# A change to a kernel

A Trainium2 kernel in Tile for eight cores. Each change is traced through the code before it is run; then its result is given, and at the end why.

## The inputs

From the reference program:

~~~python
kernel_name = 'mk_seq_preln_d1_jaxref_r4_06a885'
_drawn_inputs = setup_float32
def setup_float32(seed: int=0):
    np.random.seed(seed)
    _w = jnp.asarray
    def _L0_attn_setup():
        import jax, jax.numpy as jnp
        import numpy as np
        D_MODEL = 256
        H = 4
        DK = 128
        DV = 64
        EPS = 1e-05
        SCALE = DK ** (-0.5)
        def _delta_rule(q, k, v, beta):
            b = q.shape[0]
            qt = jnp.moveaxis(q, 1, 0)
            kt = jnp.moveaxis(k, 1, 0)
            vt = jnp.moveaxis(v, 1, 0)
            bt = jnp.moveaxis(beta, 1, 0)
            S0 = jnp.zeros((b, H, DK, DV), q.dtype)
            def step(S, inp):
                q_t, k_t, v_t, b_t = inp
                pred = jnp.einsum('bhk,bhkv->bhv', k_t, S)
                delta = (v_t - pred) * b_t[..., None]
                S = S + k_t[..., :, None] * delta[..., None, :]
                o_t = jnp.einsum('bhk,bhkv->bhv', q_t, S)
                return (S, o_t)
            _, o = jax.lax.scan(step, S0, (qt, kt, vt, bt))
            return jnp.moveaxis(o, 0, 1)
        key = jax.random.key(0)
        ks = jax.random.split(key, 8)
        w = lambda k, i, o: jax.random.normal(k, (i, o), jnp.float32) * 2.0 ** (-2.5) * (6.0 / (i + o)) ** 0.5 * 2
        return {'x': jax.random.normal(ks[0], (2, 1024, D_MODEL), jnp.float32), 'Wq': w(ks[1], D_MODEL, H * DK), 'Wk': w(ks[2], D_MODEL, H * DK), 'Wv': w(ks[3], D_MODEL, H * DV), 'Wb': w(ks[4], D_MODEL, H), 'Wg': w(ks[5], D_MODEL, H * DV), 'Wo': w(ks[6], H * DV, D_MODEL), 'norm_w': jnp.ones((DV,), jnp.float32)}
    _L0_attn_in = _L0_attn_setup()
    def _L0_ffn_setup():
        import jax, jax.numpy as jnp
        import numpy as np
        B, S, D, E, K = (4, 512, 256, 8, 2)
        H = 4 * D
        key = jax.random.key(0)
        k0, k1, k2, k3 = jax.random.split(key, 4)
        x = jax.random.normal(k0, (B, S, D), dtype=jnp.float32)
        router_w = jax.random.normal(k1, (E, D), dtype=jnp.float32) * 0.02
        w1 = jax.random.normal(k2, (E, H, D), dtype=jnp.float32) * 0.02
        w2 = jax.random.normal(k3, (E, D, H), dtype=jnp.float32) * 0.02
        return {'x': x, 'router_w': router_w, 'w1': w1, 'w2': w2}
    _L0_ffn_in = _L0_ffn_setup()
    _d = {'L0_attn_x': _L0_attn_in['x'], 'L0_attn_Wq': _L0_attn_in['Wq'], 'L0_attn_Wk': _L0_attn_in['Wk'], 'L0_attn_Wv': _L0_attn_in['Wv'], 'L0_attn_Wb': _L0_attn_in['Wb'], 'L0_attn_Wg': _L0_attn_in['Wg'], 'L0_attn_Wo': _L0_attn_in['Wo'], 'L0_attn_norm_w': _L0_attn_in['norm_w'], 'L0_ffn_router_w': _L0_ffn_in['router_w'], 'L0_ffn_w1': _L0_ffn_in['w1'], 'L0_ffn_w2': _L0_ffn_in['w2']}
    _x0 = _d['L0_attn_x']
    _d['L0_attn_x'] = jax.random.normal(jax.random.fold_in(jax.random.key(0), 1), (8, 512, 256), dtype=_x0.dtype)
    del _x0
    return _d
def setup_float32(seed=0):
    import zlib
    import numpy as np
    out = dict(_drawn_inputs(seed))
    spreads = {'L0_attn_norm_w': (1.0, 0.2)}
    factors = {}
    for name, (base, spread) in spreads.items():
        noise = np.random.default_rng([zlib.crc32(name.encode()), seed]).standard_normal(out[name].shape)
        drawn = base * np.exp(spread * noise) if base else spread * noise
        out[name] = jnp.asarray(drawn.astype(out[name].dtype))
    for name, factor in factors.items():
        out[name] = (out[name] * factor).astype(out[name].dtype)
    return out
def setup_inputs():
    return {k: jnp.asarray(v).astype(jnp.bfloat16) for k, v in setup_float32(0).items()}
~~~

## The kernel

This version passes the check below. Parts that the changes do not touch are left out, as marked.

~~~python
import numpy as np
import concourse.bass as bass
import concourse.tile as tile
from concourse import mybir
from concourse.kernels.custom_comms.operand import DstId, remote_transfer
from concourse.libnrt import PhysicalAddress, get_dma_mask_from_physical, logical_to_physical_core_id
BF = mybir.dt.bfloat16
F32 = mybir.dt.float32
F16 = mybir.dt.float16
U16 = mybir.dt.uint16
U32 = mybir.dt.uint32
I32 = mybir.dt.int32
ACT = mybir.ActivationFunctionType
OP = mybir.AluOpType
AX = mybir.AxisListType
H, DK, DV, E, CAP = 4, 128, 64, 8, 96
NCH = 4
NS = E * CAP // 128
NHF = 2
NXI = 4
NARM = 256
NEX = 3
S0 = NEX * CAP // 128
def input_shard_spec():
    return {"L0_attn_x": (("core_a", "core_b", "hbm"), None, None)}
class Sched:
    def __init__(self, banks):
        self.free = {}
        self.done = {}
        self.banks = [(0.0, b) for b in banks]
        self.ready = []
        self.parked = {}
        self.seq = 0
        self.now = 0.0
    def add(self, gen, prio=0.0, t=0.0, lag=0.0):
        self.ready.append([t, prio, self.seq, gen, None, 0, lag])
        self.seq += 1
    def sig(self, key, extra=0.0):
        self.done[key] = self.now + extra
    def give(self, bank):
        self.banks.append((self.now, bank))
        self.cur[5] = 0
    def start(self, g):
        t, req = g[0], g[4]
        if req is None:
            return t, None
        kind = req[0]
        if kind == "wait":
            for k in req[1]:
                if k not in self.done:
                    return None, None
                t = max(t, self.done[k])
            return t, None
        if kind in ("bank", "PEB"):
            if len(self.banks) <= (2 if g[1] >= 1 else 0):
                return None, None
            b = min(self.banks)
            t = max(t, b[0])
            return (t if kind == "bank" else max(t, self.free.get("PE", 0.0))), b
        if kind == "any":
            best = None
            for e, d in req[1].items():
                s = max(t, self.free.get(e, 0.0))
                if best is None or s + d < best[0]:
                    best = (s + d, s, e, d)
            return best[1], best
        return max(t, self.free.get(kind, 0.0)), None
    slack = .08
    def pe(self, t):
        return 1.0 if t < 16.0 else .65
    def engine(self, req, x):
        if req is None or req[0] in ("wait", "bank"):
            return None, 0.0
        if req[0] == "any":
            return x[2], x[3]
        return ("PE" if req[0] == "PEB" else req[0]), req[1]
    def run(self):
        while self.ready:
            cand = []
            for g in self.ready:
                s, x = self.start(g)
                if s is None:
                    continue
                e, d = self.engine(g[4], x)
                p = min(g[1], 0.0) if g[5] else g[1]
                cand.append(((max(s, g[0] + p) + g[6], g[1], g[2]), g, s, x, e, d))
            assert cand, "stuck"
            best = min(cand, key=lambda c: c[0])
            if best[4]:
                fit = [h for h in cand if h[4] == best[4] and h[2] + h[5] <= best[2] + self.slack]
                if fit:
                    best = min(fit, key=lambda c: c[0])
            _, g, s, x, _, _ = best
            req, send = g[4], None
            if req is not None:
                if req[0] in ("bank", "PEB"):
                    self.banks.remove(x)
                    send = x[1]
                    g[0] = s
                    if req[0] == "PEB":
                        g[5] = 1
                        d = req[1] * self.pe(s)
                        self.free["PE"] = s + d
                        g[0] = s + d + (0.2 if len(req) < 3 else req[2])
                elif req[0] == "wait":
                    g[0] = s
                else:
                    e, d = (x[2], x[3]) if req[0] == "any" else (req[0], req[1] * (self.pe(s) if req[0] == "PE" else 1.0))
                    self.free[e] = s + d
                    g[0] = s + d + (0.2 if len(req) < 3 else req[2])
                    send = e
            self.now = g[0]
            self.cur = g
            try:
                g[4] = g[3].send(send)
            except StopIteration:
                self.ready.remove(g)
def _consts():
    import ml_dtypes
    r = np.arange(128)
    bf = lambda a: np.asarray(a, np.float32).astype(ml_dtypes.bfloat16).view(np.uint16)
    cols = [np.eye(128)]
    f = [np.broadcast_to(np.arange(16), (128, 16)), r[:, None] + 128 * np.arange(4)[None, :],
         np.broadcast_to(CAP * np.arange(1, E + 1), (128, E)), np.full((128, 1), 1e-5), np.full((128, 1), 1e-12),
         np.full((128, 1), -0.5)]
    f32 = np.ascontiguousarray(np.concatenate(f, 1).astype(np.float32)).view(np.uint16)
    first = np.ascontiguousarray(np.concatenate([bf(np.eye(128)), f32], 1))
    cols = [(r[None, :] >= r[:, None]), (r[None, :] > r[:, None]), np.ones((128, 128))]
    for s in (1, 2, 4, 8, 16, 32, 64):
        blk = r // s
        ev = r[(blk % 2) == 0]
        cols.append(blk[:, None] == (ev // s)[None, :] + 1)
    od = r[(r % 2) == 1]
    cols.append(r[:, None] == od[None, :] - 1)
    cols.append(np.broadcast_to(CAP * np.arange(E) / 128, (128, E)))
    tok = np.broadcast_to(np.arange(512), (128, 512)).astype(np.float16).view(np.uint16)
    second = np.ascontiguousarray(np.concatenate([bf(np.concatenate(cols, 1)), tok], 1))
    return first, second
def kernel(tc, ins, outs):
    nc = tc.nc
    x, out = ins["L0_attn_x"], outs[0]
    can, cbn = _consts()
    cad = nc.inline_tensor(can, name="catab")
    cbd = nc.inline_tensor(cbn, name="cbtab")
    with tc.manual_schedule(), tc.tile_pool(name="cst", bufs=1) as cst, tc.tile_pool(name="big", bufs=1) as big, \
            tc.tile_pool(name="wk", bufs=4) as wk, tc.tile_pool(name="dr", bufs=1, space=bass.MemoryType.DRAM) as dr, \
            tc.tile_pool(name="ps", bufs=1, space=bass.MemoryType.PSUM) as ps:
        xt = big.tile([128, NCH, 256], BF, name="xt")
        xr = x[0].rearrange("(c p) d -> p c d", p=128)
        ca = cst.tile([128, can.shape[1]], U16, name="ca")
        c16 = cst.tile([128, cbn.shape[1]], U16, name="c16")
        wkt = big.tile([128, 2, 512], BF, name="wkt")
        wqt = big.tile([128, 2, 512], BF, name="wqt")
        wvg = big.tile([128, 2, 512], BF, name="wvg")
        wbt = big.tile([128, 2, 4], BF, name="wbt")
        wot = big.tile([128, 2, 256], BF, name="wot")
        rwt = big.tile([8, 256], BF, name="rwt")
        nwt = big.tile([128, 1], BF, name="nwt")
        kp = lambda w: w[:, :].rearrange("(k p) n -> p k n", p=128)
        nw2 = ins["L0_attn_norm_w"][:].rearrange("(p o) -> p o", o=1)
        nc.sync.dma_start(xt[:, 0], xr[:, 0])
        nc.scalar.dma_start(xt[:, 1:4], xr[:, 1:4])
        nc.sync.dma_start(ca[:], cad[:, :])
        nc.scalar.add_instruction(mybir.InstLoadActFuncSet(
            name=nc.get_next_instruction_name(), engine=mybir.EngineType.Activation, ins=[], outs=[], act_func_set_id=6))
        nc.sync.dma_start(wkt[:], kp(ins["L0_attn_Wk"]))
        nc.sync.dma_start(wbt[:], kp(ins["L0_attn_Wb"]))
        nc.sync.dma_start(c16[:], cbd[:, :])
        nc.sync.dma_start(wqt[:], kp(ins["L0_attn_Wq"]))
        nc.sync.dma_start(wvg[:, :, 0:256], kp(ins["L0_attn_Wv"]))
        nc.sync.dma_start(wvg[:, :, 256:512], kp(ins["L0_attn_Wg"]))
        nc.sync.dma_start(wot[:], kp(ins["L0_attn_Wo"]))
        nc.sync.dma_start(rwt[:], ins["L0_ffn_router_w"][:, :])
        nc.sync.dma_start(nwt[0:64], nw2)
        nc.sync.dma_start(nwt[64:128], nw2)
        w1T = [big.tile([128, 2, 1024], BF, name=f"w1T{e}") for e in range(E)]
        w2T = [big.tile([128, 8, 256], BF, name=f"w2T{e}") for e in range(E)]
        for e in range(E):
            nc.sync.dma_start_transpose(w1T[e][:], ins["L0_ffn_w1"][e])
            nc.sync.dma_start_transpose(w2T[e][:], ins["L0_ffn_w2"][e])
        ident = ca[:, 0:128].bitcast(BF)
        cf = ca[:, 128:].bitcast(F32)
        iota8, iotah, tokc, capn, eps5, eps12 = cf[:, 0:8], cf[:, 0:NS], cf[:, 16:20], cf[:, 20:28], cf[:, 28:29], cf[:, 29:30]
        mhalf = cf[:, 30:31]
        cb = c16[:].bitcast(BF)
        causal, triu, ones = (cb[:, i * 128:(i + 1) * 128] for i in range(3))
        maskc = {s: c16[:, 384 + 64 * i:448 + 64 * i] for i, s in enumerate((1, 2, 4, 8, 16, 32, 64))}
        mask1t = c16[:, 832:896]
        capb = cb[:, 896:904]
        iotat = c16[:, 904:1416].bitcast(F16)
        iota16 = iotat[:, 0:128]
        x1 = big.tile([128, NCH, 256], F32, name="x1")
        xd = [dr.tile([256, 256], BF, name=f"xd{i}") for i in range(2)]
        tki = [big.tile([128, NS], U32, name=f"tki{i}") for i in range(2)]
        sw = [big.tile([128, 2, NS], F32, name=f"sw{i}") for i in range(2)]
        x2T = big.tile([128, 2, 512], BF, name="x2T")
        oh = big.tile([128, NCH, 2, 8], BF, name="oh")
        fl = big.tile([128, NCH, 8], F32, name="fl")
        e8 = big.tile([128, NCH, 8], F32, name="e8")
        Z = big.tile([128, NCH], F32, name="Z")
        xhi = big.tile([128, NCH, 256], BF, name="xhi")
        mine = xhi
        xlo = big.tile([128, NCH, 256], BF, name="xlo")
        x2n = [big.tile([128, 256], BF, name=f"x2n{c}") for c in range(NCH)]
        Ag = big.tile([128, 2, NEX, CAP], BF, name="Ag")
        yT = [big.tile([128, 2, NS * 128], BF, name=f"yT{i}") for i in range(2)]
        every = big.tile([128, 7, NCH, 256], BF, name="every")
        xgT = [big.tile([128, 2, NS * 128], BF, name=f"xgT{i}") for i in range(2)]
        wv = big.tile([128, NCH, 2], F32, name="wv")
        cnt = big.tile([128, 1], I32, name="cnt")
        cnf = big.tile([128, 2], F32, name="cnf")
        xg = [[big.tile([128, 256], BF, name=f"xg{i}_{s}") if s >= (0 if i else S0) else None for s in range(NS)] for i in range(2)]
        sc = Sched([f"P{i}" for i in range(8)])
        BANK = ("bank",)
        W = lambda *k: ("wait", k)
        ANY = lambda a, v: ("any", {"ACT": a, "DVE": v})
        def pst(b, shape, name, dt=F32):
            return ps.tile(shape, dt, tag=b, bufs=1, name=name)
        def wt(shape, dt, name, bufs=4):
            return wk.tile(shape, dt, tag=name, bufs=bufs, name=name)
        def copy(e, dst, src):
            (nc.scalar.copy if e == "ACT" else nc.vector.tensor_copy)(dst, src)
        def ln(src, dst, tag, pool=False):
            st, mv, l = wt([128, 6], F32, tag + "st"), wt([128, 2], F32, tag + "mv"), wt([128, 1], F32, tag + "l")
            yield "DVE", .34
            nc.vector.bn_stats(st[:], src)
            yield "DVE", .07
            nc.vector.bn_aggr(mv[:], st[:])
            if pool:
                yield "POOL", .75
                nc.gpsimd.tensor_scalar(l[:], mv[:, 1:2], 1.0, 1e-5, OP.mult, OP.add)
                nc.gpsimd.tensor_tensor(l[:], l[:], mhalf, OP.pow)
            else:
                yield "ACT", .14
                nc.scalar.activation(l[:], mv[:, 1:2], ACT.Ln, bias=eps5)
                yield "ACT", .14
                nc.scalar.activation(l[:], l[:], ACT.Exp, scale=-0.5)
            yield "DVE", .3
            nc.vector.tensor_scalar(dst, src, mv[:, 0:1], l[:], OP.subtract, OP.mult)
        at_cm = tc.tile_pool(name="at", bufs=1)
        at = at_cm.__enter__()
        xnT = at.tile([128, 2, 512], BF, name="xnT")
        qT = at.tile([128, H, 512], BF, name="qT")
        kn = at.tile([128, NCH, 512], BF, name="kn")
        vt = at.tile([128, NCH, 256], BF, name="vt")
        gate = at.tile([128, NCH, 256], BF, name="gate")
        per = lambda n, k=NCH: [at.tile([128, H, 128], BF, name=f"{n}{c}") for c in range(k)]
        kT, Pm, Nt, WT, Dm, DT = (per(n) for n in ("kT", "Pm", "Nt", "WT", "D", "DT"))
        LV = (2, 4, 8, 16, 32, 64)
        XI = {(s, g): at.tile([128, 2, H, 128], BF, tag=f"L{g}{i}", name=f"XI{s}_{g}") for g in range(2) for i, s in enumerate(LV)}
        rwT = at.tile([128, 2, 8], BF, name="rwT")
        l1 = at.tile([128, NCH, H], F32, name="l1")
        sv = at.tile([128, NCH, H], F32, name="sv")
        sk = at.tile([128, NCH, H], F32, name="sk")
        ss = at.tile([128, NCH, H], F32, name="ss")
        oss = at.tile([128, NCH, H], F32, name="oss")
        idb = ident.unsqueeze(1).to_broadcast([128, H, 128])
        def g_pool():
            yield W("ca")
            for g in range(2):
                for c in (2 * g, 2 * g + 1):
                    yield "POOL", .55, 0.0
                    nc.gpsimd.tensor_copy(Dm[c][:], idb)
                    yield "POOL", .55, 0.0
                    nc.gpsimd.tensor_copy(DT[c][:], idb)
                    sc.sig(("D", c), .2)
                for s in LV:
                    for b in range(2):
                        yield "POOL", .55, 0.0
                        nc.gpsimd.tensor_copy(XI[s, g][:, b], idb)
                        sc.sig(("XI", s, 2 * g + b), .2)
            for k in range(2):
                yield "POOL", .9
                nc.gpsimd.tensor_scalar(wot[:, k], wot[:, k], nwt[:], None, OP.mult)
            sc.sig("wo")
        def g_ln(c):
            yield W(f"x{c}")
            xn = wt([128, 256], BF, "xn")
            yield from ln(xt[:, c], xn[:], "a")
            b = yield "PEB", .21
            pt = pst(b, [128, 2, 128], "pt", BF)
            for k in range(2):
                nc.tensor.transpose(pt[:, k], xn[:, k * 128:k * 128 + 128], ident)
            yield "DVE", .2
            nc.vector.tensor_copy(xnT[:, :, c * 128:c * 128 + 128], pt[:])
            sc.give(b)
            sc.sig(("xnT", c))
        def g_beta():
            yield W("wb", *[("xnT", c) for c in range(NCH)])
            b = yield "PEB", .2
            psB = pst(b, [128, NCH, H], "psB")
            for c in range(NCH):
                for k in range(2):
                    nc.tensor.matmul(psB[:, c], xnT[:, k, c * 128:c * 128 + 128], wbt[:, k], start=k == 0, stop=k == 1)
            yield "DVE", .08
            nc.vector.tensor_scalar(l1[:], psB[:], -1.0, 44.0, OP.mult, OP.min)
            sc.give(b)
            yield "ACT", .14
            nc.scalar.activation(l1[:], l1[:], ACT.Exp)
            yield "ACT", .14
            nc.scalar.activation(l1[:], l1[:], ACT.Ln, bias=1.0)
            sc.sig("l1")
            yield "ACT", .14
            nc.scalar.activation(sv[:], l1[:], ACT.Exp, scale=-0.5)
            sc.sig("sv")
        def halves(ap, s, odd):
            return ap.rearrange("p h (b two s) -> p h b two s", two=2, s=s)[:, :, :, odd, :]
        def halves2(ap, s, odd):
            return ap.rearrange("p (b two s) -> p b two s", two=2, s=s)[:, :, odd, :]
        def mk(m, s):
            return m.rearrange("p (b s) -> p b s", s=s).unsqueeze(1).to_broadcast([128, H, 64 // s, s])
        def cmp_(ap, s):
            return ap.rearrange("p h (b s) -> p h b s", s=s)
        def g_k(c):
            cs = slice(c * 128, c * 128 + 128)
            yield W("wk", ("xnT", c))
            b = yield "PEB", .85
            pk = pst(b, [128, H, 128], "pk")
            for k in range(2):
                nc.tensor.matmul(pk[:].rearrange("p h d -> p (h d)"), xnT[:, k, cs], wkt[:, k], start=k == 0, stop=k == 1)
            sq = wt([128, 128], BF, "sq", 1)
            for h in range(H):
                e = yield "any", {"ACT": .25, "DVE": .37}, (0.0 if h < H - 1 else .2)
                if e == "ACT":
                    nc.scalar.activation(sq[:], pk[:, h], ACT.Square, scale=DK ** -0.5, accum_out=ss[:, c, h:h + 1])
                else:
                    st6, mv2 = wt([128, 6], F32, "st6", 2), wt([128, 2], F32, "mv2", 2)
                    nc.vector.bn_stats(st6[:], pk[:, h])
                    nc.vector.bn_aggr(mv2[:], st6[:])
                    nc.vector.scalar_tensor_tensor(ss[:, c, h:h + 1], mv2[:, 0:1], mv2[:, 0:1], mv2[:, 1:2], OP.mult, OP.add)
            yield "ACT", .14
            nc.scalar.activation(sk[:, c], ss[:, c], ACT.Ln, bias=eps12, scale=float(DK))
            yield W("l1")
            yield "DVE", .07
            nc.vector.tensor_add(sk[:, c], sk[:, c], l1[:, c])
            yield "ACT", .14
            nc.scalar.activation(sk[:, c], sk[:, c], ACT.Exp, scale=-0.5)
            e = yield ANY(1.0, .6)
            if e == "ACT":
                for h in range(H):
                    nc.scalar.mul(kn[:, c, h * 128:h * 128 + 128], pk[:, h], sk[:, c, h:h + 1])
            else:
                nc.vector.tensor_tensor(kn[:, c].rearrange("p (h d) -> p h d", h=H), pk[:],
                                        sk[:, c].unsqueeze(2).to_broadcast([128, H, 128]), OP.mult)
            sc.give(b)
            b = yield "PEB", .43
            pt = pst(b, [128, H, 128], "pkt", BF)
            for h in range(H):
                nc.tensor.transpose(pt[:, h], kn[:, c, h * 128:h * 128 + 128], ident)
            yield "DVE", .33
            nc.vector.tensor_copy(kT[c][:], pt[:])
            sc.give(b)
            sc.sig(("kT", c))
            b = yield "PEB", .43
            pg = pst(b, [128, H, 128], "pg")
            for h in range(H):
                nc.tensor.matmul(pg[:, h], kT[c][:, h], kT[c][:, h])
            yield "ACT", .48
            nc.scalar.mul(Nt[c][:], pg[:], -1.0)
            sc.give(b)
            yield W(("D", c), "cb")
            yield "DVE", .34, 0.0
            nc.vector.copy_predicated(halves(Dm[c][:], 1, 0), mk(maskc[1], 1), halves(Nt[c][:], 1, 0))
            yield "DVE", .34
            nc.vector.copy_predicated(halves(DT[c][:], 1, 1), mk(mask1t, 1), halves(Nt[c][:], 1, 1))
            if c > 1:
                sc.cur[6] = .3
            for s in LV:
                xi = XI[s, c // 2][:, c % 2]
                b = yield "PEB", .21
                px = pst(b, [128, H, 64], "px")
                for h in range(H):
                    nc.tensor.matmul(px[:, h], Nt[c][:, h], halves2(Dm[c][:, h], s, 0))
                yield W(("XI", s, c))
                yield "DVE", .34
                nc.vector.copy_predicated(halves(xi, s, 0), mk(maskc[s], s), cmp_(px[:], s))
                sc.give(b)
                if s != 2:
                    yield W(("lD", c, s // 2, 1))
                for odd in ((0, 1) if s != 64 else (1,)):
                    b = yield "PEB", .21, .2
                    pd = pst(b, [128, H, 64], f"pd{odd}")
                    for h in range(H):
                        if odd:
                            nc.tensor.matmul(pd[:, h], xi[:, h], halves2(DT[c][:, h], s, 1))
                        else:
                            nc.tensor.matmul(pd[:, h], DT[c][:, h], halves2(xi[:, h], s, 0))
                    sc.add(g_lev(c, s, odd, b, pd), .01 * c, sc.now, lag=0.0 if c < 2 else .3)
                yield W(("lD", c, s, 0 if s != 64 else 1))
            sc.sig(("T", c))
            if c:
                b = yield "PEB", .43
                pw = pst(b, [128, H, 128], "pw")
                for h in range(H):
                    nc.tensor.matmul(pw[:, h], kn[:, c, h * 128:h * 128 + 128], DT[c][:, h])
                yield "ACT", .48
                nc.scalar.mul(WT[c][:], pw[:], -1.0)
                sc.give(b)
                sc.sig(("WT", c))
        def g_lev(c, s, odd, b, pd):
            e = yield ANY(.26, .33)
            copy(e, halves((DT if odd else Dm)[c][:], s, odd), cmp_(pd[:], s))
            sc.give(b)
            sc.sig(("lD", c, s, odd))
        def g_v(c):
            cs = slice(c * 128, c * 128 + 128)
            yield W("wv", "sv", ("xnT", c))
            if c > 1:
                yield W("gelu")
            b = yield "PEB", .85
            pv = pst(b, [128, 512], "pv")
            for k in range(2):
                nc.tensor.matmul(pv[:], xnT[:, k, cs], wvg[:, k], start=k == 0, stop=k == 1)
            yield "DVE", .34
            nc.vector.tensor_tensor(vt[:, c].rearrange("p (h d) -> p h d", h=H), pv[:, 0:256].rearrange("p (h d) -> p h d", h=H),
                                    sv[:, c].unsqueeze(2).to_broadcast([128, H, 64]), OP.mult)
            sc.sig(("vt", c))
            if c > 1:
                sg = wt([128, 256], BF, "sg")
                yield "ACT", .26
                nc.scalar.activation(sg[:], pv[:, 256:512], ACT.Tanh, scale=0.5)
                yield "DVE", .34
                nc.vector.scalar_tensor_tensor(gate[:, c], sg[:], 1.0, pv[:, 256:512], OP.add, OP.mult)
                sc.give(b)
            else:
                gs, eg = wt([128, 256], F32, "gs", 2), wt([128, 256], F32, "eg", 2)
                e = yield ANY(.26, .33)
                copy(e, gs[:], pv[:, 256:512])
                sc.give(b)
                yield "ACT", .31
                nc.scalar.activation(eg[:], gs[:], ACT.Exp, scale=-1.0)
                yield "POOL", .81
                nc.gpsimd.tensor_scalar(eg[:], eg[:], 1e19, None, OP.min)
                yield "ACT", .31
                nc.scalar.activation(eg[:], eg[:], ACT.Ln, bias=1.0)
                sg = wt([128, 256], BF, "sg")
                yield "ACT", .31
                nc.scalar.activation(sg[:], eg[:], ACT.Exp, scale=-1.0)
                yield "DVE", .34
                nc.vector.tensor_tensor(gate[:, c], gs[:], sg[:], OP.mult)
            sc.sig(("gate", c))
        def g_q(h):
            yield W("wq", *[("xnT", c) for c in range(NCH)])
            b = yield "PEB", .85
            pq = pst(b, [128, 512], "pq")
            for k in range(2):
                nc.tensor.matmul(pq[:], wqt[:, k, h * 128:h * 128 + 128], xnT[:, k], start=k == 0, stop=k == 1)
            e = yield ANY(.48, .6)
            if e == "ACT":
                nc.scalar.mul(qT[:, h], pq[:], DK ** -0.5)
            else:
                nc.vector.tensor_scalar(qT[:, h], pq[:], DK ** -0.5, None, OP.mult)
            sc.give(b)
            sc.sig(("q", h))
        def g_p(c):
            cs = slice(c * 128, c * 128 + 128)
            yield W(("kT", c), *[("q", h) for h in range(H)])
            b = yield "PEB", .43
            pp = pst(b, [128, H, 128], "pp")
            for h in range(H):
                nc.tensor.matmul(pp[:, h], kT[c][:, h], qT[:, h, cs])
            yield "DVE", .6
            nc.vector.tensor_tensor(Pm[c][:], pp[:], causal.unsqueeze(1).to_broadcast([128, H, 128]), OP.mult)
            sc.give(b)
            sc.sig(("P", c))
        def g_rw():
            yield W("rw")
            b = yield "PEB", .1
            pr = pst(b, [128, 2, 8], "prw", BF)
            for k in range(2):
                nc.tensor.transpose(pr[:, k], rwt[:, k * 128:k * 128 + 128], ident[0:8, 0:8])
            yield "DVE", .07
            nc.vector.tensor_copy(rwT[:], pr[:])
            sc.give(b)
            sc.sig("rwT")
        st = {}
        def g_chain():
            Sb = None
            acc = None
            for c in range(NCH):
                cs = slice(c * 128, c * 128 + 128)
                yield W(("T", c), ("vt", c))
                if c == 0:
                    bs = st["bs"] = yield BANK
                b = yield BANK
                st["po", c] = b, pst(b, [128, 2, H, 64], "ch")
                ch = st["po", c][1]
                yield "PE", .21
                for h in range(H):
                    nc.tensor.matmul(ch[:, 0, h], DT[c][:, h], vt[:, c, h * 64:h * 64 + 64], start=h == 0, stop=c == 0, skip_group_check=True)
                if c:
                    yield W(("WT", c), "Sb")
                    yield "PE", .21
                    for h in range(H):
                        nc.tensor.matmul(ch[:, 0, h], WT[c][:, h], Sb[:, h], start=False, stop=True, skip_group_check=True)
                dl = wt([128, H, 64], BF, "dl")
                yield "ACT", .26
                nc.scalar.copy(dl[:], ch[:, 0])
                if acc is None:
                    acc = st["S"] = pst(bs, [128, 512], "pS")
                    pS = acc[:, 0:256].rearrange("p (h d) -> p h d", h=H)
                Sp = Sb
                if c < NCH - 1:
                    yield "PE", .21
                    for h in range(H):
                        nc.tensor.matmul(pS[:, h], kn[:, c, h * 128:h * 128 + 128], dl[:, h], start=c == 0 and h == 0, stop=c == NCH - 2,
                                         skip_group_check=True)
                    Sb = wt([128, H, 64], BF, "Sb")
                    yield "DVE", .33
                    nc.vector.tensor_copy(Sb[:], pS)
                    sc.sig("Sb")
                    if c == NCH - 2:
                        sc.give(bs)
                yield W(("P", c))
                yield "PE", .42
                if c:
                    for h in range(H):
                        nc.tensor.matmul(ch[:, 1, h], qT[:, h, cs], Sp[:, h], start=False, stop=False, skip_group_check=True)
                for h in range(H):
                    nc.tensor.matmul(ch[:, 1, h], Pm[c][:, h], dl[:, h], start=False, stop=True, skip_group_check=True)
                sc.sig(("po", c))
        def g_post(c):
            cs = slice(c * 128, c * 128 + 128)
            yield W(("po", c), ("gate", c), "wo", "rwT")
            b, ch = st["po", c]
            po = ch[:, 1]
            osq = wt([128, 64], BF, "osq", 1)
            yield "ACT", .79
            for h in range(H):
# ... lines 530 to 535 left out
            else:
                yield "POOL", .8
                nc.gpsimd.tensor_scalar(oss[:, c], oss[:, c], 4.0 / DV, 4e-5, OP.mult, OP.add)
                nc.gpsimd.tensor_tensor(oss[:, c], oss[:, c], mhalf.to_broadcast([128, H]), OP.pow)
            og = wt([128, H * 64], BF, "og")
            if c != 1:
                yield "POOL", .7
# ... lines 543 to 554 left out
            for k in range(2):
                nc.tensor.transpose(pt[:, k], og[:, k * 128:k * 128 + 128], ident)
            ogT = wt([128, 2, 128], BF, "ogT")
            e = yield ANY(.26, .2)
            copy(e, ogT[:], pt[:])
# ... lines 560 to 579 left out
            for k in range(2):
                nc.tensor.matmul(pl[:, 0:8], x2T[:, k, cs], rwT[:, k], start=k == 0, stop=k == 1)
            mx, ix = wt([128, 8], F32, "mx"), wt([128, 8], U16, "ix")
            yield "DVE", .08
            nc.vector.max(mx[:], pl[:, 0:8])
            yield "DVE", .08
            nc.vector.max_index(ix[:], mx[:], pl[:, 0:8])
# ... lines 587 to 591 left out
            if c < 2:
                nm = wt([128, 1], F32, "nm")
                yield "DVE", .07
                nc.vector.tensor_scalar(nm[:], mx[:, 0:1], -1.0, None, OP.mult)
                yield "ACT", .3
                nc.scalar.activation(e8[:, c], mx[:], ACT.Exp, bias=nm[:], accum_out=Z[:, c:c + 1])
            else:
                nm, t8, d8 = wt([128, 1], F32, "nm"), wt([128, 8], F32, "t8", 2), wt([128, 8], F32, "d8", 2)
                yield "DVE", .07
                nc.vector.tensor_scalar(nm[:], mx[:, 0:1], -0.5, None, OP.mult)
# ... lines 602 to 609 left out
        def g_hilo(c):
            yield W(("pa", c))
            b, pa = st["pa", c]
            yield "ACT", .26
            nc.scalar.copy(x1[:, c], pa[:])
            sc.give(b)
            yield "POOL", .35
            nc.gpsimd.tensor_copy(xhi[:, c], x1[:, c])
            yield "POOL", .62
            nc.gpsimd.tensor_tensor(xlo[:, c], x1[:, c], xhi[:, c], OP.subtract)
            sc.sig(("hilo", c))
        def g_sw():
            yield W(("e8", 0), ("e8", 1), *[("gate", c) for c in range(2)], *[("kT", c) for c in range(NCH)])
            yield "ACT", 1.3
            nc.scalar.add_instruction(mybir.InstLoadActFuncSet(
                name=nc.get_next_instruction_name(), engine=mybir.EngineType.Activation, ins=[], outs=[], act_func_set_id=10))
            sc.sig("gelu")
        def g_route(hf):
# ... lines 628 to 641 left out
            if hf == 0:
                sel = wt([128, n, NEX], F32, "sel", 1)
                yield "DVE", .08, 0.0
                nc.vector.tensor_add(sel[:], oh[:, cr, 0, 0:NEX], oh[:, cr, 1, 0:NEX])
# ... lines 646 to 653 left out
            nc.vector.tensor_tensor(fl[:, cr], pr, capn.unsqueeze(1).to_broadcast([128, n, 8]), OP.is_ge)
            rb = wt([128, n, 8], F32, "rb", 2)
            yield "DVE", .08
            nc.vector.scalar_tensor_tensor(rb[:], fl[:, cr], 8192.0, pr, OP.mult, OP.add)
            yield "DVE", .08, 0.0
            nc.vector.tensor_reduce(cnf[:, hf:hf + 1], pR[:, n], AX.X, OP.max)
            sc.give(b)
            tmp, slot = wt([128, n, 2, 8], F32, "tmp", 2), wt([128, n, 2], F32, "slot", 2)
            hi, lo = wt([128, n, 2], I32, "hi", 2), wt([128, n, 2], F32, "lo", 2)
            yield "DVE", .1
            nc.vector.tensor_tensor(tmp[:], oh[:, cr], rb[:].unsqueeze(2).to_broadcast([128, n, 2, 8]), OP.mult)
# ... lines 665 to 669 left out
            nc.vector.scalar_tensor_tensor(lo[:], hi[:], -128.0, slot[:], OP.mult, OP.add)
            Lo, Hi, HV = wt([128, n, 2, 128], F16, "Lo", 2), wt([128, n, 2, NS], F32, "Hi", 2), wt([128, n, 2, 2, NS], F16, "HV", 2)
            yield "DVE", .1, 0.0
            nc.vector.tensor_tensor(Hi[:], hi[:].unsqueeze(3).to_broadcast([128, n, 2, NS]),
# ... lines 674 to 700 left out
            if hf:
                yield "DVE", .08
                nc.vector.tensor_reduce(cnt[:], cnf[:], AX.X, OP.max)
                sc.sig("cnt")
        def g_load():
            yield W("cnt", ("y", 0, E - 1))
            yield "ACT", .4
            yield "DVE", .4
            yield "PE", .4
            st["worst"] = nc.values_load(cnt[0:1, 0:1], engines=[mybir.EngineType.PE, mybir.EngineType.Activation, mybir.EngineType.DVE],
                                         min_val=0, max_val=512)
        def g_mg():
            bs, xp = [], []
            yield W(("A", 1))
            for e in range(0, NEX, 2):
                bs.append((yield BANK))
            for c in range(2):
                yield W(("A", c))
                for e in range(NEX):
                    yield "PE", .25, (0.0 if c == 0 else .2)
                    if e % 2 == 0 and len(xp) <= e // 2:
                        xp.append(pst(bs[e // 2], [128, 2, 2, CAP], f"xp{e}"))
                    for k in range(2):
                        nc.tensor.matmul(xp[e // 2][:, e % 2, k], x2n[c][:, k * 128:k * 128 + 128], Ag[:, c, e], start=c + e % 2 + k == 0, stop=c == 1,
# ... lines 725 to 740 left out
        for c in range(NCH):
            sc.add(g_k(c), .01 * c, lag=.4 if c > 1 else 0.0)
        for c in range(NCH):
            sc.add(g_v(c), 1.5 + .3 * c, lag=.9 if c > 1 else .3)
        for h in range(H):
            sc.add(g_q(h), 5.0, lag=.2)
        for c in range(NCH):
            sc.add(g_p(c), 1.0 + .5 * c, lag=.9 if c > 1 else .1)
        sc.add(g_rw(), 1.0)
        sc.add(g_chain(), -.5)
        for c in range(NCH):
            sc.add(g_post(c), -.4 + .1 * c if c < 2 else .1, lag=.1 if c > 1 else 0.0)
            sc.add(g_hilo(c), .3)
        sc.add(g_sw(), .1)
# ... lines 755 to 758 left out
        if True:
            Pts = {}
            pO = {}
            def g_gather(hf, s):
                yield W(("tki", hf))
                yield "POOL", .96, 2.2
                b = yield "PEB", .2
                pt = pst(b, [128, 2, 128], "pxg", BF)
                for k in range(2):
                    nc.tensor.transpose(pt[:, k], xg[hf][s][:, k * 128:k * 128 + 128], ident)
                e = yield ANY(.26, .2)
                f = 0 if hf else max(0, NEX * CAP - s * 128)
                copy(e, xgT[hf][:, :, s * 128 + f:s * 128 + 128], pt[:, :, f:128])
                sc.give(b)
                sc.sig(("xg", hf, s))
            def g_pt(hf):
                yield W(("sw", hf))
                for s in range(NS):
                    yield "DVE", .2, 0.0
                    if s % 4 == 0:
                        Pts[hf, s // 4] = at.tile([128, 4, 256], BF, tag=f"L{hf}{3 + s // 4}", name=f"Pt{hf}{s // 4}")
                    nc.vector.tensor_scalar(Pts[hf, s // 4][:, s % 4], iotat[:, 0:256], sw[hf][:, 0, s:s + 1], sw[hf][:, 1, s:s + 1], OP.is_equal, OP.mult)
                    sc.sig(("Pt", hf, s), .2)
            def g_exp(hf, e):
# ... lines 783 to 789 left out
                hT = at.tile([128, 8, CAP], BF, tag=f"L0{i % 3}", name="hT")
                for g in ((0, 1, 2, 3), (4, 5, 6, 7)):
                    b = yield "PEB", .32, 0.0
                    ph = pst(b, [128, 4, CAP], "ph")
                    for j, ht in enumerate(g):
                        if j == 2:
                            yield "PE", .32, 0.0
                        for k in range(2):
                            nc.tensor.matmul(ph[:, j], w1T[e][:, k, ht * 128:ht * 128 + 128], xgT[hf][:, k, es], start=k == 0, stop=k == 1)
# ... lines 799 to 803 left out
                for d in range(2):
                    if d:
                        yield "PE", .64
                    for ht in range(8):
                        nc.tensor.matmul(py[:, d], w2T[e][:, ht, d * 128:d * 128 + 128], hT[:, ht], start=ht == 0, stop=ht == 7)
# ... lines 809 to 813 left out
            def g_gelu(hf, e, g, b, ph, hT):
                yield W("gelu")
                yield "ACT", .4
                nc.scalar.activation(hT[:, g[0]:g[-1] + 1], ph[:, 0:len(g)], ACT.Gelu)
                sc.give(b)
                sc.sig(("h", hf, e, g[0]))
            def g_seed(hf):
                yield W(("hilo", 2 * hf), ("hilo", 2 * hf + 1), ("y", hf, 0))
                b = yield BANK
                yield "PE", .81, 0.0
                pO[hf] = pst(b, [128, 2, 256], f"pO{hf}")
                for c in range(2):
                    nc.tensor.matmul(pO[hf][:, c], ident, xhi[:, 2 * hf + c], start=c == 0, stop=False, skip_group_check=True)
                    nc.tensor.matmul(pO[hf][:, c], ident, xlo[:, 2 * hf + c], start=False, stop=False, skip_group_check=True)
                sc.sig(("seed", hf))
            def g_tr(hf, s):
                yield W(*[("y", hf, e) for e in range(s * 128 // CAP, min(E, -(-(s + 1) * 128 // CAP)))])
                b = yield "PEB", .2
                pt = pst(b, [128, 2, 128], "pyt", BF)
                for k in range(2):
                    nc.tensor.transpose(pt[:, k], yT[hf][:, k, s * 128:s * 128 + 128], ident)
                ys = wk.tile([128, 256], BF, tag="ys", name="ys")
                st["ys", hf, s] = ys
                e = yield ANY(.26, .2)
                copy(e, ys[:], pt[:].rearrange("p k d -> p (k d)"))
                sc.give(b)
                sc.sig(("ys", hf, s))
            def g_comb(hf):
                yield W(("seed", hf))
                for s in range(NS):
                    yield W(("Pt", hf, s), ("ys", hf, s))
                    yield "PE", .41, (0.2 if s == NS - 1 else 0.0)
                    for c in range(2):
                        nc.tensor.matmul(pO[hf][:, c], Pts[hf, s // 4][:, s % 4, c * 128:c * 128 + 128], st["ys", hf, s][:], start=False, stop=s == NS - 1, skip_group_check=True)
                sc.sig(("fin", hf))
            for hf in range(2):
# ... lines 850 to 852 left out
                for e in range(E):
                    sc.add(g_exp(hf, e), .3 + .05 * e, lag=1.1)
                sc.add(g_seed(hf), .5, lag=.2)
                for q in range(NS):
                    sc.add(g_tr(hf, q), -.1)
                sc.add(g_comb(hf), -.05)
            sc.run()
            with tc.If(st["worst"] > CAP):
                wo = big.tile([128, NCH, 2, 8], F32, name="wo")
                wov = big.tile([128, NCH, 8], F32, name="wov")
                hds = [at.tile([128, 2, 512], BF, tag=t, name=f"hd{t}") for t in ("L10", "L11", "L12", "L15")]
# ... lines 864 to 871 left out
                sA, sB, sC, sD, sE = (tc.alloc_semaphore(f"ovf{i}") for i in range(5))
# ... lines 873 to 925 left out
~~~

## The check

Each version is built for the chip and then run in the instruction-level simulator with its race detector on. The run must end, and the outputs must be finite and agree with the reference within bounds. A version can fail by a data race, a semaphore race, a deadlock, NaN or inf, wrong values, a read of memory that it has not written, or a refusal by the build. The simulator fills memory that was never written with NaN and refuses most reads of bytes that still belong to an earlier tile. Tile gives a tile its slot at its first write; tiles of one tag take their slots in the order in which the code first writes them, while other ready work may be reordered; a deadlock over slots is found when the kernel is built.

## Change 1, to the kernel above

~~~diff
--- before.py
+++ after.py
@@ -82,8 +82,11 @@
                 if s is None:
                     continue
                 e, d = self.engine(g[4], x)
+                if e == "PE":
+                    d *= self.pe(s)
                 p = min(g[1], 0.0) if g[5] else g[1]
-                cand.append(((max(s, g[0] + p) + g[6], g[1], g[2]), g, s, x, e, d))
+                lag = g[6] * max(0.0, 1.0 - (s - g[0]) / 3.0) if g[6] < 1.0 else g[6]
+                cand.append(((max(s, g[0] + p) + lag, g[1], g[2]), g, s, x, e, d))
             assert cand, "stuck"
             best = min(cand, key=lambda c: c[0])
             if best[4]:
~~~

### Trace

1. The diff has one hunk, in `Sched.run`.
   - `d *= self.pe(s)` scales the PE duration held in the candidate tuple.
   - `lag` replaces `g[6]` in the sort key. It decays linearly over 3.0 units of waiting when `g[6] < 1.0`.
   - No tile, tag, shape, index, PSUM bank name or semaphore is edited. What moves is the order in which generator steps emit instructions, and which engine an `"any"` step picks.

2. Does the scaled `d` count twice? The tuple's `d` is read only in `h[2] + h[5] <= best[2] + self.slack`. The commit unpacks `_, g, s, x, _, _ = best` and recomputes `req[1] * self.pe(s)` in both the PEB and PE branches. Below t = 16 the factor is 1.0. From there a .21 step counts as .1365, so more short PE steps qualify as fillers. There is no double scaling.

3. Is the lag arithmetic sound? Every `start` path returns at least `t = g[0]`, so `s - g[0]` is never negative. With lag .4: no wait gives .4, 1.5 units give .2, and 3 or more give 0. `g_exp` has 1.1 and is untouched. `sc.cur[6] = .3` also decays. The key stays finite, so the arithmetic closes.

4. Can a consumer now be emitted before its producer? A `"wait"` step returns `None, None` while any key is missing from `self.done`, whatever its sort key. `g_k` first: `W("wk", ("xnT", c))` precedes the `pk` matmuls. Middle: the `s = 4` level waits on `("lD", c, 2, 1)` before reading `DT`. Last: `s = 64` signals only odd = 1, and the closing wait asks for exactly that. `g_comb` waits on `("seed", hf)`, then `("Pt", hf, s)` and `("ys", hf, s)`. Program order therefore still carries each printed dependency, and Tile builds the semaphores from it.

5. Can a PSUM bank be shared by two live groups? A bank leaves `self.banks` when granted and returns only at `sc.give(b)`, after the last reader is emitted. Example: `pt` in `g_k` is given back after the `kT[c]` copy. Each bank is its own tag with `bufs=1`, so the next tile waits for the release. The PSUM page of the Trainium skill says a start flag clears written-bits over the whole bank and the quadrants written. In `ch` only `h == 0` starts, and `ch[:, 1]` follows with `start=False` under the same generator. Reordering other generators cannot enter that bank.

6. Can the activation tables be swapped too early? The Trainium skill's ScalarE page warns that a function missing from the active set gives wrong results silently. The set-10 load waits for `("e8", 0)`, `("e8", 1)`, gates 0 and 1 and every `kT`. Printed `Ln`/`Exp` users in `g_k` and `g_v(0..1)` precede those signals; `g_v(2..3)` and `g_gelu` wait on `"gelu"`. Signals hold this order, not lag.

7. Can bank holding reach `"stuck"`? `g_k` holds `pk` over `W("l1")`, at most four banks of eight. Requests with priority 1 or more are refused when two or fewer are free, leaving a reserve for the others. A smaller lag may raise concurrent holders, but the printed lines show no closed cycle. Parts of `g_post` and `g_mg` are left out, so no full bound is formed.

8. Can a rotating work tile be overrun? `ys` has 4 slots for 12 tiles: `g_tr` writes and `g_comb` frees. `g_tr` and `g_comb` have zero lag, so the change does not touch them directly; `g_seed` decays from .2 downward. `sq` has one slot and is written across four separate `"any"` steps. If c = 2 writes it, c = 3 writes its own, and c = 2 writes again, the slot would be wanted before its release: a slot deadlock.

9. Does the decay create that interleaving? A generator that just ran has its lag back at .4, while a waiting peer's has shrunk, so the peer is favoured. The old key leaned the same way: the runner's `g[0] + p` is s + .02 against s for the waiting peer. For c = 0 and 1 the lag is 0 and ties go to c = 0. Separate `pk` matmuls cost .85 each against about 1.0 for four ACT heads, so overlap is narrow. The question stays open as a possibility; no certain interleaving follows.

10. Slots of `hT` and `Pts` reuse `XI` tags. `Pts[1]` follows `("sw", 1)` and `Pts[0]` follows `("sw", 0)`. The `g_exp` lines that gate `hT` are partly left out, but its lag is unchanged.

11. Weighing: data order, banks and tables are held by signals independent of the sort key. The riskiest access is the single-slot `sq`; no printed line forbids interleaving, yet none forces it, and c = 0 and 1 keep their zero lag. The forecast is a pass, with a slot deadlock as the main alternative.

Verdict before the run: it passes the check (chance of passing: 69 in 100).

### Result

The version deadlocked.

~~~text
concourse.bass_interp.DeadlockException: Deadlock detected!
Tile sq_356 (needed by I-377, InstActivation from kernel.py::328) is waiting for a slot of tag 'sq' (without tag= or offset=, a tile's tag is its name) of pool 'wk' (bufs=1); all of that tag's slots are held by sq_342.
If the tiles on a line above must be live at the same time, raise bufs= for their tag or give some of them another tag.
Core 0, ins I-387, InstActivation from kernel.py::328 deadlocked waiting for instruction I-377, InstActivation from kernel.py::328 to start in instruction I-387
Core 0, ins I-389, InstActivation from kernel.py::328 deadlocked waiting for instruction I-377, InstActivation from kernel.py::328 to complete in instruction I-389
Core 0, ins I-399, InstActivation from kernel.py::335 deadlocked waiting for instruction I-390, InstActivation from kernel.py::328 to complete in instruction I-399
Core 0, ins I-399, InstActivation from kernel.py::335 deadlocked waiting for instruction 
~~~

## Trying a fix

Step 8 found this. I-377 is a head write needing `sq_356` while `sq_342` holds the one slot; I-387 and I-389 are queued behind I-377. The decaying `lag` lets `g_k` peers alternate between heads. The repair gives each head its own short-lived tile, taking no more space.

~~~diff
--- before.py
+++ after.py
@@ -322,8 +322,8 @@
             for k in range(2):
                 nc.tensor.matmul(pk[:].rearrange("p h d -> p (h d)"), xnT[:, k, cs], wkt[:, k], start=k == 0, stop=k == 1)
-            sq = wt([128, 128], BF, "sq", 1)
             for h in range(H):
                 e = yield "any", {"ACT": .25, "DVE": .37}, (0.0 if h < H - 1 else .2)
                 if e == "ACT":
+                    sq = wt([128, 128], BF, "sq", 1)
                     nc.scalar.activation(sq[:], pk[:, h], ACT.Square, scale=DK ** -0.5, accum_out=ss[:, c, h:h + 1])
                 else:
~~~

Each `sq` tile now has one write and no reader, so its slot is free before the next head's write, whichever chunk that belongs to. `st6` and `mv2` already live inside one step. Space and emission order stay the same. The remaining risk is a second slot deadlock that this one hid: `ys` has 4 slots for 12 tiles, and the `hT` tags rotate by three. `ys` depends on an order that the decay may shift, and part of the `hT` gating is left out. Chance of passing: 77 in 100.

The patched version passed the check.

The pass confirms that the one-slot cycle on `sq` is gone and that no second deadlock was behind it; the patched version was not run on a chip. Of the two instructions queued behind I-377, I-387 waits for it to start and I-389 for it to complete. The patch cures the fault and gives up no part of the change. More `bufs` for `sq` at the same place would cost space.

## Why change 1 failed

Tile frees a slot only after all accessors of its tile, and under `tc.manual_schedule()` a chunk's later square comes behind the peer's in ACT's order. Before the change two chunks of lag .4 tied at equal `s`, and the smaller `g[1]` (.02 against .03) kept the lower one running. Now a peer left waiting .25 has .4·(1 − .25/3) ≈ .367 against the runner's .4 and wins. Chunks 2 and 3 are the likely pair. The run does not separate the decay from the other edited line, `d *= self.pe(s)`, which can also move steps.

On a chip. The build stops while the instructions are being ordered, so no program exists and nothing reaches a chip.

The trace in hindsight. Step 8 described the fatal interleaving, then step 9 played it down: "The old key leaned the same way: the runner's `g[0] + p` is s + .02". After a PEB step `g[5]` is 1 until `give`, so `p = min(g[1], 0.0)` is 0 throughout the `sq` loop; the .02 does not exist there. At equal `s` the old key kept the lower chunk running, and the new one lets a waiting peer overtake it.

Step 8 is also wrong that the change does not touch `g_tr` and `g_comb` directly. Their lag is zero, but `engine` returns "PE" for their PE and PEB steps, so `d` is scaled for them from t = 16 on and they qualify as fillers more often.

"overlap is narrow" set .85 of matmul against about 1.0 of heads without following the waiting chunk's key. Step 11 then counted zero lag on chunks 0 and 1 as comfort, although chunks 2 and 3 carry .4.

Step 4's signals order data; they put nothing around the `sq` slot. In the passing kernel the order chosen by the key was what kept the slot from being wanted too early. The patched version no longer depends on that order for `sq`.

To carry over. When a change alters the sort key of a generator scheduler, recompute it for the peers inside every stretch that yields between accesses to a tile whose tag has fewer slots than there are peers (here `bufs=1`). If a waiting peer can win there, the slot and an engine order fixed by `tc.manual_schedule()` can form a cycle.
